# A change to a kernel

A Trainium2 kernel in raw Bass. Each change is traced through the code before it is run; then its result is given, and at the end why.

## The inputs

From the reference program:

~~~python
kernel_name = 'mk_seq_postln_d1_jaxref_r8_41ce86'
_drawn_inputs = setup_inputs
def setup_inputs(seed: int=0):
    np.random.seed(seed)
    _w = jnp.asarray
    def _L0_attn_setup():
        import jax, jax.numpy as jnp
        import numpy as np
        HEADS = 16
        DIM_HEAD = 64
        B, T, C = (4, 256, 128)
        def apply_rope(x):
            d = x.shape[-1]
            seq_len = x.shape[1]
            inv_freq = 1.0 / 10000.0 ** (jnp.arange(0, d, 2, dtype=jnp.float32) / d)
            pos = jnp.arange(seq_len, dtype=jnp.float32)
            ang = pos[:, None] * inv_freq[None, :]
            sin = jnp.sin(ang)[None]
            cos = jnp.cos(ang)[None]
            x1, x2 = (x[..., 0::2], x[..., 1::2])
            rot = jnp.stack([x1 * cos - x2 * sin, x1 * sin + x2 * cos], axis=-1)
            return rot.reshape(x.shape)
        key = jax.random.key(seed)
        ks = jax.random.split(key, 6)
        inner = HEADS * DIM_HEAD
        w = 0.02
        return {'x': jax.random.normal(ks[0], (B, T, C), dtype=jnp.float32), 'Wq': jax.random.normal(ks[1], (C, inner), dtype=jnp.float32) * w, 'Wk': jax.random.normal(ks[2], (C, inner), dtype=jnp.float32) * w, 'Wv': jax.random.normal(ks[3], (C, inner), dtype=jnp.float32) * w, 'Wo': jax.random.normal(ks[4], (inner, C), dtype=jnp.float32) * w, 'bo': jnp.zeros((C,), dtype=jnp.float32)}
    _L0_attn_in = _L0_attn_setup()
    def _L0_ffn_setup():
        import jax, jax.numpy as jnp
        import numpy as np
        B, S, H, E, K, I = (4, 256, 128, 8, 2, 512)
        GATE_EPS = 1e-06
        LN_EPS = 1e-05
        key = jax.random.key(seed)
        k0, k1, k2, k3 = jax.random.split(key, 4)
        x = jax.random.normal(k0, (B, S, H), jnp.float32)
        gate_w = jax.random.normal(k1, (E, H), jnp.float32) * np.float32(np.sqrt(2.0 / (H + E)))
        expert_bias = jnp.zeros((E,), jnp.float32)
        w_up = jax.random.normal(k2, (E, I, H), jnp.float32) * np.float32(np.sqrt(2.0 / (H + I)))
        w_down = jax.random.normal(k3, (E, H, I), jnp.float32) * np.float32(np.sqrt(2.0 / (H + I)))
        return {'x': x, 'gate_w': gate_w, 'expert_bias': expert_bias, 'w_up': w_up, 'w_down': w_down}
    _L0_ffn_in = _L0_ffn_setup()
    _d = {'L0_attn_x': _L0_attn_in['x'], 'L0_attn_Wq': _L0_attn_in['Wq'], 'L0_attn_Wk': _L0_attn_in['Wk'], 'L0_attn_Wv': _L0_attn_in['Wv'], 'L0_attn_Wo': _L0_attn_in['Wo'], 'L0_attn_bo': _L0_attn_in['bo'], 'L0_ffn_gate_w': _L0_ffn_in['gate_w'], 'L0_ffn_expert_bias': _L0_ffn_in['expert_bias'], 'L0_ffn_w_up': _L0_ffn_in['w_up'], 'L0_ffn_w_down': _L0_ffn_in['w_down']}
    _x0 = _d['L0_attn_x']
    _d['L0_attn_x'] = jax.random.normal(jax.random.fold_in(jax.random.key(seed), 1), (8, 512, 128), dtype=_x0.dtype)
    del _x0
    return _d
def setup_inputs(seed=0):
    import zlib
    import numpy as np
    out = dict(_drawn_inputs(seed))
    spreads = {'L0_attn_bo': (0.0, 0.1), 'L0_ffn_expert_bias': (0.0, 0.1)}
    factors = {'L0_attn_Wq': 8.0, 'L0_attn_Wk': 8.0}
    for name, (base, spread) in spreads.items():
        noise = np.random.default_rng([zlib.crc32(name.encode()), seed]).standard_normal(out[name].shape)
        drawn = base * np.exp(spread * noise) if base else spread * noise
        out[name] = jnp.asarray(drawn.astype(out[name].dtype))
    for name, factor in factors.items():
        out[name] = (out[name] * factor).astype(out[name].dtype)
    return out
~~~

## The kernel

This version passes the check below. Parts that the changes do not touch are left out, as marked.

~~~python
import concourse.bass as bass
from concourse import mybir
from contextlib import ExitStack
F32 = mybir.dt.float32
F32R = mybir.dt.float32r
ALU = mybir.AluOpType
ACT = mybir.ActivationFunctionType
AX = mybir.AxisListType
P = 128
B, T, C = 8, 512, 128
D = 64
HEADS = 16
PAIRS = HEADS // 2
E, I = 8, 512
QB = T // P
NT = B * QB
IB = I // P
UNITS = B * PAIRS
BLK = 2 * QB
ORDER = [(0, 3), (1, 3), (0, 2), (1, 2), (0, 0), (1, 0), (0, 1), (1, 1)]
GROUPS = [[3], [2, 0], [1]]
FIRST_OF = [0, 2, 6]
DONE_BY = [2, 6, 8]
VS = 4
K = 2
TILES = (B * T * K + E * (P - 1)) // P + 1
TILES += -TILES % 4
REGION = B * T + P
SPARE = E * REGION
Y0 = TILES * P
ROW = C + 2
XT = 4
LN_EPS = 1e-5
SEED, LOGITS_READ, SHIFTED, CHOSEN, RANKS_READ, SLOTS, ROUTE = 5, 6, 8, 19, 24, 32, 32
STATS_AT, NORM_AT, TURN_AT, LOGITS_AT, PICK_AT, CHOOSE_AT, PLACE_AT = 1, 2, 3, 4, 5, 6, 7
POOL_SET = 13
MAGIC = 1.5 * 2.0 ** 23
I32 = mybir.dt.int32
GATE_EPS = 1e-6
ROOT_SEED = float(0x5F3759DF)
NEWTON = 3
NEG = -3.0e38
HUGE = 3.0e38
def build_block(nc, xT_h, x_h, wqk_h, wv_h, wo_h, bo_h, cos_h, sin_h, gate_h, ebias_h, wup_h, wdown_h, xrows, yrows, out_h):
    ctx = ExitStack()
    with ctx:
        def sb(name, shape, dtype=F32):
            return ctx.enter_context(nc.sbuf_tensor(name, shape, dtype))
        def ps(name, shape=(P, 512)):
            return ctx.enter_context(nc.psum_tensor(name, list(shape), F32))
        def sem(name):
            return ctx.enter_context(nc.semaphore(name))
# ... lines 53 to 68 left out
        pad_rows = sb("pad_rows", [P, ROW])
        x_acc = sb("x_acc", [P, NT, C])
        x_next = sb("x_next", [P, T])
        x_cur = sb("x_cur", [P, T])
        x_hi, x_lo = sb("x_hi", [P, T], F32R), sb("x_lo", [P, T], F32R)
        wqk = sb("wqk", [P, PAIRS // 2, 2, 4 * P], F32R)
        wv = sb("wv", [P, PAIRS, P])
        wo = [sb(f"wo{i}", [P, C]) for i in range(2)]
        qT = [sb(f"qT{i}", [P, T]) for i in range(2)]
        kT = [sb(f"kT{i}", [P, T]) for i in range(2)]
        V = [sb(f"V{i}", [P, QB, P]) for i in range(VS)]
        PT = [sb(f"PT{i}", [P, 2, QB, T]) for i in range(2)]
        OT = [sb(f"OT{i}", [P, T]) for i in range(2)]
        Sm_of = {3: sb("Sm3", [P, 2, T]), 2: sb("Sm2", [P, 2, 3 * P]), 0: sb("Sm0", [P, 2, P]), 1: sb("Sm1", [P, 2, 2 * P])}
# ... lines 83 to 91 left out
        rstd, var_eps, root_t = (sb(n, [P, QB]) for n in ("rstd", "var_eps", "root_t"))
        half_bits = sb("half_bits", [P, QB], I32)
        x1T = sb("x1T", [P, T])
        lg, wt, w2, cc, slots_f = (sb(n, [P, QB, E]) for n in ("lg", "wt", "w2", "cc", "slots_f"))
        chosen = sb("chosen", [P, K, QB, E])
        placed = sb("placed", [P, K, QB, E])
        m1, m2, s1, den = (sb(n, [P, QB]) for n in ("m1", "m2", "s1", "den"))
# ... lines 99 to 110 left out
        tile_expert = sb("tile_expert", [1, TILES], I32)
        tile_row = sb("tile_row", [1, TILES], I32)
        pad_at = sb("pad_at", [1, E], I32)
        wup = sb("wup", [P, E * I])
        wdown = sb("wdown", [P, E * IB, C])
        xt = [sb(f"xt{i}", [P, ROW]) for i in range(XT)]
        xT = [sb(f"xT{i}", [P, P]) for i in range(2)]
        w_tile = [sb(f"w_tile{i}", [P, I]) for i in range(2)]
        hT = [sb(f"hT{i}", [P, I]) for i in range(2)]
        w_stage = [w_tile[0], w_tile[1], hT[0], hT[1]]
# ... lines 121 to 129 left out
        SB = [ps(f"SB{i}") for i in range(4)]
        TB = ps("TB", (P, 2, 512))
        AB = ps("AB")
        OB = ps("OB")
        XB, HB, FB = [AB, SB[3]], SB[0:2], [OB, SB[2]]
        consts_in = sem("consts_in")
        x_in = sem("x_in")
        x0_in, wv_in, x_next_in = sem("x0_in"), sem("wv_in"), sem("x_next_in")
        wqk_in = [sem(f"wqk_in{i}") for i in range(PAIRS // 2)]
        w_high, w_split = sem("w_high"), sem("w_split")
        x_high, x_split, x_moved = sem("x_high"), sem("x_split"), sem("x_moved")
        wo_in = [sem("wo_in0"), sem("wo_in1")]
        pool_set = sem("pool_set")
        q_proj, k_proj, v_proj = sem("q_proj"), sem("k_proj"), sem("v_proj")
        q_read, k_read = sem("q_read"), sem("k_read")
        q_mul, k_mul = sem("q_mul"), sem("k_mul")
        q_ready, k_ready, v_ready = sem("q_ready"), sem("k_ready"), sem("v_ready")
# ... lines 147 to 150 left out
        y_read = sem("y_read")
        transposed = sem("transposed")
        pt_ready = sem("pt_ready")
        pv_done = sem("pv_done")
# ... lines 155 to 170 left out
        w_in = sem("w_in")
# ... lines 172 to 186 left out
        def x_tile(b, i):
            return x_acc[:, bass.ds(b * QB + i, 1), :].rearrange("p a c -> p (a c)")
        def y_buf(b):
            flat = PT[b // 4][:, :, :, :].rearrange("p h b q -> p (h b q)")
            n = QB * K * C
            return flat[:, (b % 4) * n:(b % 4 + 1) * n].rearrange("p (t c) -> p t c", t=QB)
        block = ctx.enter_context(nc.Block())
        def wait(eng, semaphore, count):
            if not isinstance(count, int) or count > 0:
                eng.wait_ge(semaphore, count)
        def last_batch(batch):
            return batch == B - 1
        def attention_units(emit):
            for u in range(UNITS):
                emit(u, u % 2, u % PAIRS, u // PAIRS, u == 0, u == UNITS - 1)
# ... lines 202 to 209 left out
        def norm_order(delay):
            pairs = [((0, k), (1, k - 1)) if delay == 1 else ((1, k - 2), (0, k)) for k in range(B + 2)]
            return [(n, b) for pair in pairs for n, b in pair if 0 <= b < B]
        def gathered(n, b):
            return norm_order(1).index((n, b)) + 1
        def scaled(n, b):
            return norm_order(2).index((n, b)) + 1
        @block.sync
        def _(sp):
            def attention_loads(u, p, n, batch, first, last):
                if first:
                    sp.dma_start(x_cur[:, :], xT_h[:, 0:T]).then_inc(x0_in, 16)
                    for i in range(PAIRS // 2):
                        sp.dma_start(w_stage[i][:, :], wqk_h[:, i * 4 * P:(i + 1) * 4 * P]).then_inc(wqk_in[i], 16)
                        if i == 0:
                            for dst, src in ((cos_t, cos_h), (sin_t, sin_h), (bo_t, bo_h), (gate_t, gate_h), (ebias_t, ebias_h)):
                                sp.dma_start(dst[:, :], src).then_inc(consts_in, 16)
                            sp.dma_start(wv[:, :, :], wv_h.rearrange("c (p n) -> c p n", p=PAIRS)).then_inc(wv_in, 16)
                if n == 0 and not last_batch(batch):
                    wait(sp, x_moved, batch)
                    wait(sp, x_split, batch)
                    sp.dma_start(x_next[:, :], xT_h[:, bass.ds(batch * T + T, T)]).then_inc(x_next_in, 16)
                wait(sp, y_done, u - 1)
                sp.dma_start(wo[p][:, :], wo_h[bass.ds((u % PAIRS) * P, P), :]).then_inc(wo_in[p], 16)
                if first:
                    sp.dma_start(x_acc[:, :, :], x_h.rearrange("(t p) c -> p t c", p=P)).then_inc(x_in, 16)
                if isinstance(u, int) and u == 1:
                    sp.dma_start(wup[:, :], wup_h).then_inc(w_in, 16)
                    sp.dma_start(wdown[:, :, :], wdown_h).then_inc(w_in, 16)
                    sp.wait_ge(pad_set, 1)
                    sp.dma_start(xrows[SPARE:SPARE + P, :], pad_rows[:, :]).then_inc(spare_sent, 16)
                if n == TURN_AT and batch > 0:
                    copy_rows(batch - 1)
            def copy_rows(b):
                sp.wait_ge(x1_ready, (QB + 1) * (b + 1))
                sp.dma_start(pay[b % 2][:, :, 1, 0:C], pay[b % 2][:, :, 0, 0:C]).then_inc(pay_copied, 16)
                sp.dma_start(x_acc[:, b * QB:b * QB + QB, :], pay[b % 2][:, :, 0, 0:C]).then_inc(x1_kept, 16)
            attention_units(attention_loads)
            copy_rows(B - 1)
            sp.wait_ge(pads_ready, 1)
            for e in range(E):
                row = sp.value_load(pad_at[0:1, e:e + 1], min_val=0, max_val=SPARE)
                sp.dma_start(xrows[bass.ds(row, P), :], pad_rows[:, :]).then_inc(pads_sent, 16)
            for i in range(2):
                sp.wait_ge(rows_sent[i], 16 * QB * K * B // 2)
            sp.wait_ge(pads_sent, 16 * E)
            sp.wait_ge(spare_sent, 16)
            sp.wait_ge(tables_ready, 1)
            def tile_loads(t, s, first, last):
                wait(sp, x_tr, t - XT + 1)
                wait(sp, meta_taken, t - XT + 1)
                row = sp.value_load(tile_row[0:1, bass.ds(t, 1)], min_val=0, max_val=SPARE)
                sp.dma_start(xt[s][:, :], xrows[bass.ds(row, P), :]).then_inc(xt_in[s], 16)
            tiles(sp, tile_loads)
            for s in range(XT):
                sp.wait_ge(ys_sent[s], 16 * (TILES // XT))
            y_v = yrows[Y0:Y0 + B * T * K, :].rearrange("(t p k) c -> p t (k c)", p=P, k=K)
            for b in range(B):
                sp.dma_start(y_buf(b), y_v[:, QB * b:QB * b + QB, :]).then_inc(y_in[b], 16)
            out_v = out_h.rearrange("(t p) c -> p t c", p=P)
            for b in range(B):
                sp.wait_ge(normed2, scaled(1, b))
                sp.wait_ge(last_normed, b + 1)
                sp.dma_start(out_v[:, QB * b:QB * b + QB, :], f_acc[:, QB * b:QB * b + QB, :]).then_inc(out_sent, 16)
            sp.wait_ge(out_sent, 16 * B)
        @block.gpsimd
        def _(pool):
# ... lines 277 to 297 left out
            def rotate_q(u, p):
                pool.wait_ge(q_read, u + 1)
                nc.gpsimd.tensor_tensor(q_rot[:, :], q_rot[:, :], sin_t[:, :], ALU.mult).then_inc(q_mul, 1)
                wait(pool, scored, BLK * (u - 1))
                pool.wait_ge(q_mul, u + 1)
                nc.gpsimd.tensor_tensor(qT[p][:, :], q_cos[:, :], q_rot[:, :], ALU.add).then_inc(q_ready, 1)
            def rotate_k(u, p):
                pool.wait_ge(k_read, u + 1)
                nc.gpsimd.tensor_tensor(k_rot[:, :], k_rot[:, :], sin_t[:, :], ALU.mult).then_inc(k_mul, 1)
                wait(pool, scored, BLK * (u - 1))
                pool.wait_ge(k_mul, u + 1)
                nc.gpsimd.tensor_tensor(kT[p][:, :], k_cos[:, :], k_rot[:, :], ALU.add).then_inc(k_ready, 1)
            def split_weights(i):
                pool.wait_ge(wqk_in[i], 16)
                nc.gpsimd.tensor_copy(wqk[:, i, 0, :], w_stage[i][:, :]).then_inc(w_high, 1)
                pool.wait_ge(w_high, i + 1)
                nc.gpsimd.tensor_tensor(wqk[:, i, 1, :], w_stage[i][:, :], wqk[:, i, 0, :], ALU.subtract).then_inc(w_split, 1)
            def norm_x1(b):
                pool.wait_ge(routed, ROUTE * b + SEED)
                wait(pool, rows_sent[b % 2], 16 * QB * K * (b // 2))
                for i in range(NEWTON):
                    done = NEWTON * 4 * b + 4 * i
                    wait(pool, refined, done)
                    nc.gpsimd.tensor_tensor(root_t[:, :], rstd[:, :], rstd[:, :], ALU.mult).then_inc(refined, 1)
                    pool.wait_ge(refined, done + 1)
                    nc.gpsimd.tensor_tensor(root_t[:, :], root_t[:, :], var_eps[:, :], ALU.mult).then_inc(refined, 1)
                    pool.wait_ge(refined, done + 2)
                    nc.gpsimd.tensor_scalar(root_t[:, :], root_t[:, :], -0.5, 1.5, ALU.mult, ALU.add).then_inc(refined, 1)
                    pool.wait_ge(refined, done + 3)
                    nc.gpsimd.tensor_tensor(rstd[:, :], rstd[:, :], root_t[:, :], ALU.mult).then_inc(refined, 1)
                pool.wait_ge(refined, NEWTON * 4 * (b + 1))
                for i in range(QB):
                    nc.gpsimd.tensor_scalar(pay[b % 2][:, i, 0, 0:C], x_acc[:, b * QB + i, :], mv[:, i, 0:1], rstd[:, i:i + 1],
                                            ALU.subtract, ALU.mult).then_inc(x1_ready, 1)
                nc.gpsimd.tensor_copy(pay[b % 2][:, :, :, C + 1], row_id[:, b * QB:b * QB + QB, :]).then_inc(x1_ready, 1)
            def rows_ready(b):
                pool.wait_ge(routed, ROUTE * b + SLOTS)
                pool.wait_ge(pay_copied, 16 * (b + 1))
            def send_row(b, choice):
                i, k = choice // K, choice % K
                nc.gpsimd.indirect_dma_start(
                    out=xrows, out_offset=bass.IndirectOffsetOnAxis(ap=slot[b % 2][:, k, i:i + 1], axis=0),
                    in_=pay[b % 2][:, i, k, :], in_offset=None).then_inc(rows_sent[b % 2], 16)
            def split_x(batch, u):
                pool.wait_ge(x_high, batch + 1)
                nc.gpsimd.tensor_tensor(x_lo[:, :], x_next[:, :], x_hi[:, :], ALU.subtract).then_inc(x_split, 1)
            def attention(u, p, n, batch, first, last):
                if n == PAIRS - 2 and not last_batch(batch):
                    split_x(batch, u)
                if not last:
                    rotate_k(u + 1, 1 - p)
                if batch > 0 and n == NORM_AT:
                    norm_x1(batch - 1)
                if batch > 1:
                    if n == 0:
                        rows_ready(batch - 2)
                    send_row(batch - 2, n)
                if not (last_batch(batch) and n >= PAIRS - 2):
                    rotate_q(u + 2, p)
                if 2 <= u < 2 + PAIRS // 2:
                    pool.wait_ge(q_ready, u + 3)
                    split_weights(u - 2)
            rotate_q(0, 0)
            rotate_q(1, 1)
            attention_units(attention)
            rows_ready(B - 2)
# ... lines 364 to 378 left out
            def sum_choices(b):
                y = y_buf(b)
                pool.wait_ge(y_in[b], 16)
                nc.gpsimd.tensor_tensor(f_acc[:, QB * b:QB * b + QB, :], y[:, :, 0:C], y[:, :, C:K * C],
                                        ALU.add).then_inc(y_summed, 1)
            def norm_last(b):
                i = QB * b + QB - 1
                pool.wait_ge(factors_ready, scaled(1, b))
                nc.gpsimd.tensor_scalar(f_acc[:, i, :], f_acc[:, i, :], mv2[:, 1, i, 0:1], rstd2[:, 1, i:i + 1],
                                        ALU.subtract, ALU.mult).then_inc(last_normed, 1)
# ... lines 389 to 395 left out
        def _(pe):
            def project(bank, n, which, batch):
                at = (n % 2) * 2 * P + which * P
                if isinstance(batch, int) and batch == 0:
                    return nc.tensor.matmul(bank[:, :], w_stage[n // 2][:, at:at + P], x_cur[:, :], start=True, stop=True)
                high, low = (wqk[:, n // 2, i, at:at + P] for i in range(2))
                nc.tensor.matmul(bank[:, :], high, x_hi[:, :], start=True, stop=False)
                nc.tensor.matmul(bank[:, :], low, x_hi[:, :], start=False, stop=False)
                return nc.tensor.matmul(bank[:, :], high, x_lo[:, :], start=False, stop=True)
            def project_q(u, n, batch):
                if isinstance(batch, int) and batch == 0:
                    pe.wait_ge(wqk_in[n // 2], 16)
                    pe.wait_ge(x0_in, 16)
                elif n == 0:
                    pe.wait_ge(w_split, PAIRS // 2)
                    pe.wait_ge(x_split, batch)
                if isinstance(u, int) and u == 1:
                    pe.wait_ge(q_read, 1)
                else:
                    wait(pe, v_ready, u)
                project(AB, n, 0, batch).then_inc(q_proj, 1)
            def project_k(u, n, batch, bank=AB):
                if bank is AB:
                    pe.wait_ge(q_read, u + 1)
                project(bank, n, 1, batch).then_inc(k_proj, 1)
            def project_v(u, n, batch, bank=AB):
                if u == 0:
                    pe.wait_ge(wv_in, 16)
                if bank is AB:
                    pe.wait_ge(k_read, u + 1)
                if n == 0:
                    wait(pe, x_moved, batch)
                for kb in range(QB):
                    last = nc.tensor.matmul(bank[:, kb * P:kb * P + P], x_cur[:, kb * P:kb * P + P],
                                            wv[:, n, :], start=True, stop=True)
                last.then_inc(v_proj, 1)
            def score(u, p, group):
                for i, qb in enumerate(GROUPS[group]):
                    at = 3 * P * i
                    for h in range(2):
                        half = slice(D * h, D * h + D)
                        nc.tensor.matmul(SB[2 * (group % 2) + h][:, at:at + (qb + 1) * P], qT[p][half, qb * P:qb * P + P],
                                         kT[p][half, 0:(qb + 1) * P], start=True, stop=True).then_inc(scored, 1)
            def transpose(u, p, group):
                pe.wait_ge(exped, BLK * u + DONE_BY[group])
                if group == 2:
                    wait(pe, y_read, 2 * u)
                else:
                    wait(pe, pt_ready, 3 * u + (group if group else -1))
                for i, qb in enumerate(GROUPS[group]):
                    for h in range(2):
                        j = ORDER.index((h, qb))
                        for kb in range(qb + 1):
                            if group == 2:
                                bank = SB[2][:, (2 * h + kb) * P:(2 * h + kb + 1) * P]
                            else:
                                bank = TB[:, h, (3 * i + kb) * P:(3 * i + kb + 1) * P]
                            last = nc.tensor.transpose(bank, Pr[j][:, kb * P:kb * P + P], ident[:, :])
                last.then_inc(transposed, 1)
            def attend(u, p, n):
                pe.wait_ge(v_ready, u + 1)
                wait(pe, o_ready, u)
                for kb in reversed(range(QB)):
                    if kb > 0:
                        pe.wait_ge(pt_ready, 3 * u + QB - kb)
                    for h in range(2):
                        last = nc.tensor.matmul(OB[D * h:D * h + D, kb * P:T], V[n % VS][:, kb, D * h:D * h + D],
                                                PT[p][:, h, kb, kb * P:T], start=(kb == QB - 1), stop=(kb == 0),
                                                skip_group_check=True)
                last.then_inc(pv_done, 1)
            def project_out(u, p):
                pe.wait_ge(wo_in[p], 16 * (u // 2 + 1))
# ... lines 468 to 474 left out
            def transpose_x1(b, outputs):
                pe.wait_ge(x1_ready, (QB + 1) * (b + 1))
                pe.wait_ge(o_ready, outputs)
                for i in range(QB):
                    last = nc.tensor.transpose(OB[:, i * P:i * P + P], pay[b % 2][:, i, 0, 0:C], ident[:, :])
                last.then_inc(x1_tr, 1)
# ... lines 481 to 487 left out
            def rank(b, outputs):
# ... lines 489 to 491 left out
                nc.tensor.matmul(OB[:, 0:QB * E], before_t[:, :], flat, start=True, stop=True)
                nc.tensor.matmul(OB[:, QB * E:2 * QB * E], ones_t[:, :], flat, start=True, stop=True).then_inc(ranked, 1)
            def attention(u, p, n, batch, first, last):
                if first:
                    project_q(0, 0, 0)
                    project_k(0, 0, 0, SB[2])
                    project_v(0, 0, 0, SB[3])
                    project_q(1, 1, 0)
                    pe.wait_ge(pool_set, POOL_SET)
                following = ((n + 1) % PAIRS, batch + 1 if n == PAIRS - 1 else batch)
                second = ((n + 2) % PAIRS, batch + 1 if n >= PAIRS - 2 else batch)
                pe.wait_ge(q_ready, u + 1)
                pe.wait_ge(k_ready, u + 1)
                wait(pe, maxed, BLK * u)
                score(u, p, 0)
                if not first:
                    transpose(u - 1, 1 - p, 1)
                if not last:
                    project_k(u + 1, *following)
                if not first:
                    transpose(u - 1, 1 - p, 2)
                    if batch > 0 and n == TURN_AT + 1:
                        pe.wait_ge(x1T_ready, batch)
                    if batch > 0 and n == LOGITS_AT + 1:
                        pe.wait_ge(routed, ROUTE * (batch - 1) + LOGITS_READ)
                    if batch > 0 and n == CHOOSE_AT + 1:
                        pe.wait_ge(routed, ROUTE * (batch - 1) + RANKS_READ)
                    attend(u - 1, 1 - p, (n - 1) % PAIRS)
                if first:
                    pe.wait_ge(k_read, 1)
                    pe.wait_ge(v_ready, 1)
                else:
                    wait(pe, y_read, 2 * (u - 1))
                    pe.wait_ge(pt_ready, 3 * u)
                score(u, p, 1)
                pe.wait_ge(maxed, BLK * u + DONE_BY[0])
                score(u, p, 2)
                if not last:
                    project_v(u + 1, *following)
                if batch > 0 and n == TURN_AT:
                    transpose_x1(batch - 1, u)
                if batch > 0 and n == LOGITS_AT:
                    logits(batch - 1, u)
                if batch > 0 and n == CHOOSE_AT:
                    rank(batch - 1, u)
                transpose(u, p, 0)
                if not (last_batch(batch) and n >= PAIRS - 2):
                    project_q(u + 2, *second)
                if not first:
                    pe.wait_ge(maxed, BLK * u + DONE_BY[1])
                    project_out(u - 1, 1 - p)
# ... lines 543 to 554 left out
            def transpose_x(t, s):
                p = s % 2
                pe.wait_ge(xt_in[s], 16 * (t // XT + 1))
                nc.tensor.transpose(XB[p][:, 0:P], xt[s][:, 0:C], ident[:, :]).then_inc(x_tr, 1)
# ... lines 559 to 566 left out
            def down(t, s, e):
                p = s % 2
                pe.wait_ge(gelu_done, t + 1)
                wait(pe, y_ready, t - 1)
                for ib in range(IB):
                    last = nc.tensor.matmul(FB[p][:, 0:C], hT[p][:, ib * P:ib * P + P],
                                            wdown[:, bass.ds(e * IB + ib, 1), :].rearrange("p a c -> p (a c)"),
                                            start=(ib == 0), stop=(ib == IB - 1))
                last.then_inc(down_done, 1)
            def expert(t):
                return pe.value_load(tile_expert[0:1, bass.ds(t, 1)], min_val=0, max_val=E - 1)
            def ffn(t, s, first, last):
                if first:
                    pe.wait_ge(tables_ready, 1)
                    pe.wait_ge(w_in, 32)
                    pe.wait_ge(routed, ROUTE * B)
                    pe.wait_ge(y_read, 2 * UNITS)
                    pe.wait_ge(v_ready, UNITS)
                    transpose_x(0, 0)
                e = None if first else expert(t - 1)
                if not last:
# ... lines 588 to 592 left out
            down(TILES - 1, XT - 1, expert(TILES - 1))
        @block.scalar
        def _(act):
            def copy_v(u, n, bank=AB):
                act.wait_ge(v_proj, u + 1)
                wait(act, pv_done, u - VS + 1)
                nc.scalar.activation(V[n % VS][:, :, :], bank[:, :].rearrange("k (b f) -> k b f", b=QB), ACT.Copy).then_inc(v_ready, 1)
            def exp(u, p, j):
                g, (h, qb) = BLK * u + j, ORDER[j]
                group = [qb in members for members in GROUPS].index(True)
                act.wait_ge(maxed, g + 1)
                if j == FIRST_OF[group]:
                    wait(act, transposed, 3 * (u - 1) + group + 1)
                if j == 0:
                    wait(act, inverted, u - 1)
                n = (qb + 1) * P
                nc.scalar.activation(Pr[j][:, 0:n], Sm[j], ACT.Exp, bias=nmax[:, j:j + 1], scale=-1.0,
                                     accum_out=rsum[p][:, h * QB + qb:h * QB + qb + 1]).then_inc(exped, 1)
            def copy_pt(u, p, group):
                act.wait_ge(transposed, 3 * u + group + 1)
                if group == 0:
                    wait(act, pv_done, u - 1)
                for i, qb in enumerate(GROUPS[group]):
                    if group == 2:
                        source = SB[2][:, :].rearrange("k (h b q) -> k h b q", h=2, q=P)
                    else:
                        source = TB[:, :, 3 * P * i:(3 * i + qb + 1) * P].rearrange("k h (b q) -> k h b q", q=P)
                    last = nc.scalar.activation(PT[p][:, :, 0:qb + 1, qb * P:qb * P + P], source, ACT.Copy)
                last.then_inc(pt_ready, 1)
            def copy_o(u, p):
                act.wait_ge(pv_done, u + 1)
                wait(act, y_done, u - 1)
                nc.scalar.activation(OT[p][:, :], OB[:, :], ACT.Copy).then_inc(o_ready, 1)
            def copy_x1T(b):
                act.wait_ge(x1_tr, b + 1)
                nc.scalar.activation(x1T[:, :], OB[:, :], ACT.Copy).then_inc(x1T_ready, 1)
            def exp_logits(b):
                act.wait_ge(routed, ROUTE * b + SHIFTED)
                nc.scalar.activation(wt[:, :, :], lg[:, :, :], ACT.Exp).then_inc(gate_exp, 1)
            def attention(u, p, n, batch, first, last):
                if first:
                    copy_v(0, 0, SB[3])
                else:
                    copy_pt(u - 1, 1 - p, 1)
                    copy_pt(u - 1, 1 - p, 2)
                if n == PAIRS - 2 and not last_batch(batch):
                    act.wait_ge(x_next_in, 16 * (batch + 1))
                    act.wait_ge(k_proj, u + 2)
                    nc.scalar.activation(x_hi[:, :], x_next[:, :], ACT.Copy).then_inc(x_high, 1)
                exp(u, p, 0)
                exp(u, p, 1)
                if n == PAIRS - 1 and not last:
                    act.wait_ge(v_proj, u + 1)
                    nc.scalar.activation(x_cur[:, :], x_next[:, :], ACT.Copy).then_inc(x_moved, 1)
                if not first:
                    copy_o(u - 1, 1 - p)
                exp(u, p, 2)
                if not last:
                    copy_v(u + 1, n + 1)
                exp(u, p, 3)
                copy_pt(u, p, 0)
                exp(u, p, 4)
                exp(u, p, 5)
                if batch > 0 and n == TURN_AT:
                    copy_x1T(batch - 1)
                exp(u, p, 6)
                exp(u, p, 7)
                if batch > 0 and n == PICK_AT:
                    exp_logits(batch - 1)
# ... lines 662 to 669 left out
            def copy_xT(t, s):
                act.wait_ge(x_tr, t + 1)
                nc.scalar.activation(xT[s % 2][:, :], XB[s % 2][:, 0:P], ACT.Copy).then_inc(xT_ready, 1)
# ... lines 673 to 680 left out
            def root2_of(n, b):
                of = slice(QB * b, QB * b + QB)
                act.wait_ge(var2, gathered(n, b))
                nc.scalar.activation(sd2[:, n, of], mv2[:, n, of, 1], ACT.Sqrt, bias=eps_t[:, 0:1]).then_inc(root2, 1)
# ... lines 685 to 702 left out
            def done(ins):
                steps[0] += 1
                ins.then_inc(chain, 1)
                dve.wait_ge(chain, steps[0])
            swap = [i ^ 1 for i in range(32)]
            def rope_q(u):
                dve.wait_ge(q_proj, u + 1)
                wait(dve, q_ready, u)
                nc.vector.tensor_tensor(q_cos[:, :], AB[:, :], cos_t[:, :], ALU.mult)
                nc.vector.stream_shuffle(q_rot[:, :], AB[:, :], swap).then_inc(q_read, 1)
            def rope_k(u):
                dve.wait_ge(k_proj, u + 1)
                wait(dve, k_ready, u)
                nc.vector.tensor_tensor(k_cos[:, :], AB[:, :], cos_t[:, :], ALU.mult)
                nc.vector.stream_shuffle(k_rot[:, :], AB[:, :], swap).then_inc(k_read, 1)
# ... lines 718 to 751 left out
            def over_e(t):
                return t[:, :].unsqueeze(2).to_broadcast([P, QB, E])
            def over_t(t):
                return t[:, :].unsqueeze(1).to_broadcast([P, QB, E])
# ... lines 756 to 836 left out
            def attention(u, p, n, batch, first, last):
                if first:
                    dve.wait_ge(consts_in, 16 * 5)
                    rope_q(0)
                    first_k()
                    rope_q(1)
                    nc.vector.memset(eps_t[:, :], LN_EPS).then_inc(eps_set, 1)
                    dve.wait_ge(pool_set, POOL_SET)
                mask_max(u, 0)
                mask_max(u, 1)
                if batch > 0:
                    if n == STATS_AT:
                        normalize(batch - 1)
                    if n == PICK_AT:
                        pick_first(batch - 1)
                    if n == CHOOSE_AT:
                        pick_second(batch - 1)
                    if n == PLACE_AT:
                        place_rows(batch - 1)
                if not last:
                    rope_k(u + 1)
                for j in range(2, BLK):
                    mask_max(u, j)
                    if u == 1 and j < 2 + QB:
                        dve.wait_ge(x_in, 16)
                        part = x_acc[:, (j - 2) * NT // QB:(j - 1) * NT // QB, :]
                        nc.vector.tensor_tensor(part, part, bo_t[:, :].unsqueeze(1).to_broadcast([P, NT // QB, C]),
                                                ALU.add).then_inc(x_set, 1)
                if not (last_batch(batch) and n >= PAIRS - 2):
                    rope_q(u + 2)
                if batch > 0 and n == LOGITS_AT:
                    read_logits(batch - 1)
                if batch > 0 and n == CHOOSE_AT:
                    read_ranks(batch - 1)
                if not first:
                    scale_y(u - 1, 1 - p)
# ... lines 873 to 892 left out
            def by_expert(t):
                return t[0:1, 0:E].unsqueeze(1).to_broadcast([1, TILES, E])
            def by_tile(t):
                return t[0:1, :].unsqueeze(2).to_broadcast([1, TILES, E])
# ... lines 897 to 915 left out
            def take_expert(t, s):
                e = dve.value_load(tile_expert[0:1, bass.ds(t, 1)], min_val=0, max_val=E - 1)
                wait(dve, up_done, t - 1)
                nc.vector.tensor_copy(w_tile[s % 2][:, :], wup[:, bass.ds(e * I, I)]).then_inc(w_ready, 1)
# ... lines 920 to 929 left out
            def weight_y(t, s):
                dve.wait_ge(meta_taken, t + 1)
                dve.wait_ge(down_done, t + 1)
                nc.vector.tensor_scalar(ys[s][:, :], FB[s % 2][:, 0:C], y_weight[s][:, :], None, ALU.mult).then_inc(y_ready, 1)
# ... lines 934 to 945 left out
            def invert_root(n, b):
                of = slice(QB * b, QB * b + QB)
                dve.wait_ge(root2, gathered(n, b))
                nc.vector.reciprocal(rstd2[:, n, of], sd2[:, n, of]).then_inc(root_inverted, 1)
# ... lines 950 to 983 left out
def rope_tables():
# ... lines 985 to 988 left out
    cos = np.tile(np.repeat(np.cos(ang), 2, axis=0), (2, 1))
    sin = np.tile((np.sin(ang)[:, None, :] * sign).reshape(D, T), (2, 1))
    return np.ascontiguousarray(cos, np.float32), np.ascontiguousarray(sin, np.float32)
def kernel(**inputs):
# ... lines 993 to 1015 left out
    args = [nc.dram_tensor(k, v.shape, mybir.dt.from_np(v.dtype), kind="ExternalInput").ap() for k, v in arrays.items()]
    args.append(nc.dram_tensor("xrows", (SPARE + P, ROW), F32, kind="Internal").ap())
    args.append(nc.dram_tensor("yrows", (Y0 + B * T * K, C), F32, kind="Internal").ap())
    out = nc.dram_tensor("out_0", (B * T, C), F32, kind="ExternalOutput").ap()
# ... lines 1020 to 1023 left out
~~~

## The check

Each version is built for the chip and then run in the instruction-level simulator with its race detector on. The run must end, and the outputs must be finite and agree with the reference within bounds. A version can fail by a data race, a semaphore race, a deadlock, NaN or inf, wrong values, a read of memory that it has not written, or a refusal by the build. The simulator fills memory that was never written with NaN and refuses most reads of bytes that still belong to an earlier tile.

## Change 1, to the kernel above

~~~diff
--- before.py
+++ after.py
@@ -22,6 +22,7 @@
 FIRST_OF = [0, 2, 6]
 DONE_BY = [2, 6, 8]
 VS = 4
+VBLOCKS = B * PAIRS // VS * QB
 K = 2
 TILES = (B * T * K + E * (P - 1)) // P + 1
 TILES += -TILES % 4
@@ -32,6 +33,7 @@
 XT = 4
 LN_EPS = 1e-5
 SEED, LOGITS_READ, SHIFTED, CHOSEN, RANKS_READ, SLOTS, ROUTE = 5, 6, 8, 19, 24, 32, 32
+HIGH_AT, SPLIT_AT = 1, 3
 STATS_AT, NORM_AT, TURN_AT, LOGITS_AT, PICK_AT, CHOOSE_AT, PLACE_AT = 1, 2, 3, 4, 5, 6, 7
 POOL_SET = 13
 MAGIC = 1.5 * 2.0 ** 23
@@ -69,14 +71,14 @@
         pad_rows = sb("pad_rows", [P, ROW])
         x_acc = sb("x_acc", [P, NT, C])
         x_next = sb("x_next", [P, T])
-        x_cur = sb("x_cur", [P, T])
-        x_hi, x_lo = sb("x_hi", [P, T], F32R), sb("x_lo", [P, T], F32R)
+        x_hi, x_lo = ([sb(f"{n}{i}", [P, T], F32R) for i in range(2)] for n in ("x_hi", "x_lo"))
         wqk = sb("wqk", [P, PAIRS // 2, 2, 4 * P], F32R)
-        wv = sb("wv", [P, PAIRS, P])
+        wv = sb("wv", [P, PAIRS * P])
+        wv_parts = sb("wv_parts", [P, 2, PAIRS * P], F32R)
         wo = [sb(f"wo{i}", [P, C]) for i in range(2)]
         qT = [sb(f"qT{i}", [P, T]) for i in range(2)]
         kT = [sb(f"kT{i}", [P, T]) for i in range(2)]
-        V = [sb(f"V{i}", [P, QB, P]) for i in range(VS)]
+        V = sb("V", [P, 2, QB, VS * P])
         PT = [sb(f"PT{i}", [P, 2, QB, T]) for i in range(2)]
         OT = [sb(f"OT{i}", [P, T]) for i in range(2)]
         Sm_of = {3: sb("Sm3", [P, 2, T]), 2: sb("Sm2", [P, 2, 3 * P]), 0: sb("Sm0", [P, 2, P]), 1: sb("Sm1", [P, 2, 2 * P])}
@@ -92,6 +94,7 @@
         rstd, var_eps, root_t = (sb(n, [P, QB]) for n in ("rstd", "var_eps", "root_t"))
         half_bits = sb("half_bits", [P, QB], I32)
         x1T = sb("x1T", [P, T])
+        x_first = x1T
         lg, wt, w2, cc, slots_f = (sb(n, [P, QB, E]) for n in ("lg", "wt", "w2", "cc", "slots_f"))
         chosen = sb("chosen", [P, K, QB, E])
         placed = sb("placed", [P, K, QB, E])
@@ -111,7 +114,7 @@
         tile_expert = sb("tile_expert", [1, TILES], I32)
         tile_row = sb("tile_row", [1, TILES], I32)
         pad_at = sb("pad_at", [1, E], I32)
-        wup = sb("wup", [P, E * I])
+        wup = V[:, :, :, :].rearrange("p g b n -> p (g b n)")
         wdown = sb("wdown", [P, E * IB, C])
         xt = [sb(f"xt{i}", [P, ROW]) for i in range(XT)]
         xT = [sb(f"xT{i}", [P, P]) for i in range(2)]
@@ -131,13 +134,16 @@
         TB = ps("TB", (P, 2, 512))
         AB = ps("AB")
         OB = ps("OB")
+        def v_bank(block):
+            return [SB[3][:, :], TB[:, 0, :], TB[:, 1, :], OB[:, :]][block]
         XB, HB, FB = [AB, SB[3]], SB[0:2], [OB, SB[2]]
         consts_in = sem("consts_in")
         x_in = sem("x_in")
         x0_in, wv_in, x_next_in = sem("x0_in"), sem("wv_in"), sem("x_next_in")
+        wv_high, wv_split = sem("wv_high"), sem("wv_split")
         wqk_in = [sem(f"wqk_in{i}") for i in range(PAIRS // 2)]
         w_high, w_split = sem("w_high"), sem("w_split")
-        x_high, x_split, x_moved = sem("x_high"), sem("x_split"), sem("x_moved")
+        x_high, x_split = sem("x_high"), sem("x_split")
         wo_in = [sem("wo_in0"), sem("wo_in1")]
         pool_set = sem("pool_set")
         q_proj, k_proj, v_proj = sem("q_proj"), sem("k_proj"), sem("v_proj")
@@ -218,23 +224,24 @@
         def _(sp):
             def attention_loads(u, p, n, batch, first, last):
                 if first:
-                    sp.dma_start(x_cur[:, :], xT_h[:, 0:T]).then_inc(x0_in, 16)
+                    sp.dma_start(x_first[:, :], xT_h[:, 0:T]).then_inc(x0_in, 16)
                     for i in range(PAIRS // 2):
                         sp.dma_start(w_stage[i][:, :], wqk_h[:, i * 4 * P:(i + 1) * 4 * P]).then_inc(wqk_in[i], 16)
                         if i == 0:
                             for dst, src in ((cos_t, cos_h), (sin_t, sin_h), (bo_t, bo_h), (gate_t, gate_h), (ebias_t, ebias_h)):
                                 sp.dma_start(dst[:, :], src).then_inc(consts_in, 16)
-                            sp.dma_start(wv[:, :, :], wv_h.rearrange("c (p n) -> c p n", p=PAIRS)).then_inc(wv_in, 16)
+                            sp.dma_start(wv[:, :], wv_h).then_inc(wv_in, 16)
                 if n == 0 and not last_batch(batch):
-                    wait(sp, x_moved, batch)
+                    wait(sp, x_high, batch)
                     wait(sp, x_split, batch)
+                    if batch == 1:
+                        sp.wait_ge(v_proj, 3 * QB)
                     sp.dma_start(x_next[:, :], xT_h[:, bass.ds(batch * T + T, T)]).then_inc(x_next_in, 16)
                 wait(sp, y_done, u - 1)
                 sp.dma_start(wo[p][:, :], wo_h[bass.ds((u % PAIRS) * P, P), :]).then_inc(wo_in[p], 16)
                 if first:
                     sp.dma_start(x_acc[:, :, :], x_h.rearrange("(t p) c -> p t c", p=P)).then_inc(x_in, 16)
                 if isinstance(u, int) and u == 1:
-                    sp.dma_start(wup[:, :], wup_h).then_inc(w_in, 16)
                     sp.dma_start(wdown[:, :, :], wdown_h).then_inc(w_in, 16)
                     sp.wait_ge(pad_set, 1)
                     sp.dma_start(xrows[SPARE:SPARE + P, :], pad_rows[:, :]).then_inc(spare_sent, 16)
@@ -245,6 +252,8 @@
                 sp.dma_start(pay[b % 2][:, :, 1, 0:C], pay[b % 2][:, :, 0, 0:C]).then_inc(pay_copied, 16)
                 sp.dma_start(x_acc[:, b * QB:b * QB + QB, :], pay[b % 2][:, :, 0, 0:C]).then_inc(x1_kept, 16)
             attention_units(attention_loads)
+            sp.wait_ge(pv_done, UNITS)
+            sp.dma_start(wup, wup_h).then_inc(w_in, 16)
             copy_rows(B - 1)
             sp.wait_ge(pads_ready, 1)
             for e in range(E):
@@ -312,6 +321,12 @@
                 nc.gpsimd.tensor_copy(wqk[:, i, 0, :], w_stage[i][:, :]).then_inc(w_high, 1)
                 pool.wait_ge(w_high, i + 1)
                 nc.gpsimd.tensor_tensor(wqk[:, i, 1, :], w_stage[i][:, :], wqk[:, i, 0, :], ALU.subtract).then_inc(w_split, 1)
+            def split_values(i):
+                half = slice(i * VS * P, (i + 1) * VS * P)
+                pool.wait_ge(wv_in, 16)
+                nc.gpsimd.tensor_copy(wv_parts[:, 0, half], wv[:, half]).then_inc(wv_high, 1)
+                pool.wait_ge(wv_high, i + 1)
+                nc.gpsimd.tensor_tensor(wv_parts[:, 1, half], wv[:, half], wv_parts[:, 0, half], ALU.subtract).then_inc(wv_split, 1)
             def norm_x1(b):
                 pool.wait_ge(routed, ROUTE * b + SEED)
                 wait(pool, rows_sent[b % 2], 16 * QB * K * (b // 2))
@@ -340,12 +355,13 @@
                     in_=pay[b % 2][:, i, k, :], in_offset=None).then_inc(rows_sent[b % 2], 16)
             def split_x(batch, u):
                 pool.wait_ge(x_high, batch + 1)
-                nc.gpsimd.tensor_tensor(x_lo[:, :], x_next[:, :], x_hi[:, :], ALU.subtract).then_inc(x_split, 1)
+                nc.gpsimd.tensor_tensor(x_lo[(batch + 1) % 2][:, :], x_next[:, :], x_hi[(batch + 1) % 2][:, :],
+                                        ALU.subtract).then_inc(x_split, 1)
             def attention(u, p, n, batch, first, last):
-                if n == PAIRS - 2 and not last_batch(batch):
-                    split_x(batch, u)
                 if not last:
                     rotate_k(u + 1, 1 - p)
+                if n == SPLIT_AT and not last_batch(batch):
+                    split_x(batch, u)
                 if batch > 0 and n == NORM_AT:
                     norm_x1(batch - 1)
                 if batch > 1:
@@ -357,6 +373,8 @@
                 if 2 <= u < 2 + PAIRS // 2:
                     pool.wait_ge(q_ready, u + 3)
                     split_weights(u - 2)
+                if 2 + PAIRS // 2 <= u < 4 + PAIRS // 2:
+                    split_values(u - 2 - PAIRS // 2)
             rotate_q(0, 0)
             rotate_q(1, 1)
             attention_units(attention)
@@ -397,11 +415,11 @@
             def project(bank, n, which, batch):
                 at = (n % 2) * 2 * P + which * P
                 if isinstance(batch, int) and batch == 0:
-                    return nc.tensor.matmul(bank[:, :], w_stage[n // 2][:, at:at + P], x_cur[:, :], start=True, stop=True)
+                    return nc.tensor.matmul(bank[:, :], w_stage[n // 2][:, at:at + P], x_first[:, :], start=True, stop=True)
                 high, low = (wqk[:, n // 2, i, at:at + P] for i in range(2))
-                nc.tensor.matmul(bank[:, :], high, x_hi[:, :], start=True, stop=False)
-                nc.tensor.matmul(bank[:, :], low, x_hi[:, :], start=False, stop=False)
-                return nc.tensor.matmul(bank[:, :], high, x_lo[:, :], start=False, stop=True)
+                nc.tensor.matmul(bank[:, :], high, x_hi[batch % 2][:, :], start=True, stop=False)
+                nc.tensor.matmul(bank[:, :], low, x_hi[batch % 2][:, :], start=False, stop=False)
+                return nc.tensor.matmul(bank[:, :], high, x_lo[batch % 2][:, :], start=False, stop=True)
             def project_q(u, n, batch):
                 if isinstance(batch, int) and batch == 0:
                     pe.wait_ge(wqk_in[n // 2], 16)
@@ -411,23 +429,38 @@
                     pe.wait_ge(x_split, batch)
                 if isinstance(u, int) and u == 1:
                     pe.wait_ge(q_read, 1)
-                else:
-                    wait(pe, v_ready, u)
+                elif u < 2 + VBLOCKS - QB:
+                    wait(pe, v_ready, QB + u - 1)
+                elif u > 1:
+                    pe.wait_ge(k_read, u)
                 project(AB, n, 0, batch).then_inc(q_proj, 1)
             def project_k(u, n, batch, bank=AB):
                 if bank is AB:
                     pe.wait_ge(q_read, u + 1)
                 project(bank, n, 1, batch).then_inc(k_proj, 1)
-            def project_v(u, n, batch, bank=AB):
-                if u == 0:
-                    pe.wait_ge(wv_in, 16)
-                if bank is AB:
-                    pe.wait_ge(k_read, u + 1)
-                if n == 0:
-                    wait(pe, x_moved, batch)
-                for kb in range(QB):
-                    last = nc.tensor.matmul(bank[:, kb * P:kb * P + P], x_cur[:, kb * P:kb * P + P],
-                                            wv[:, n, :], start=True, stop=True)
+            def project_v(block, bank=None):
+                group, i = block // QB, block % QB
+                tokens = slice(i * P, i * P + P)
+                pairs = slice(group % 2 * VS * P, (group % 2 + 1) * VS * P)
+                if bank is None:
+                    bank = AB[:, :]
+                    pe.wait_ge(k_read, block - QB + 2)
+                if group < 3:
+                    x = x_first
+                    if block == 0:
+                        pe.wait_ge(wv_in, 16)
+                    if group == 2:
+                        x = x_next
+                        pe.wait_ge(x_next_in, 16)
+                    last = nc.tensor.matmul(bank, x[:, tokens], wv[:, pairs], start=True, stop=True)
+                else:
+                    if i == 0:
+                        pe.wait_ge(x_split, group // 2)
+                        pe.wait_ge(wv_split, 2)
+                    high, low = x_hi[group // 2 % 2][:, tokens], x_lo[group // 2 % 2][:, tokens]
+                    nc.tensor.matmul(bank, high, wv_parts[:, 0, pairs], start=True, stop=False)
+                    nc.tensor.matmul(bank, high, wv_parts[:, 1, pairs], start=False, stop=False)
+                    last = nc.tensor.matmul(bank, low, wv_parts[:, 0, pairs], start=False, stop=True)
                 last.then_inc(v_proj, 1)
             def score(u, p, group):
                 for i, qb in enumerate(GROUPS[group]):
@@ -439,7 +472,7 @@
             def transpose(u, p, group):
                 pe.wait_ge(exped, BLK * u + DONE_BY[group])
                 if group == 2:
-                    wait(pe, y_read, 2 * u)
+                    wait(pe, y_read, 2 * u - 1)
                 else:
                     wait(pe, pt_ready, 3 * u + (group if group else -1))
                 for i, qb in enumerate(GROUPS[group]):
@@ -453,13 +486,13 @@
                             last = nc.tensor.transpose(bank, Pr[j][:, kb * P:kb * P + P], ident[:, :])
                 last.then_inc(transposed, 1)
             def attend(u, p, n):
-                pe.wait_ge(v_ready, u + 1)
+                pe.wait_ge(v_ready, QB * (u // VS + 1))
                 wait(pe, o_ready, u)
                 for kb in reversed(range(QB)):
                     if kb > 0:
                         pe.wait_ge(pt_ready, 3 * u + QB - kb)
                     for h in range(2):
-                        last = nc.tensor.matmul(OB[D * h:D * h + D, kb * P:T], V[n % VS][:, kb, D * h:D * h + D],
+                        last = nc.tensor.matmul(OB[D * h:D * h + D, kb * P:T], V[:, u // VS % 2, kb, u % VS * P + D * h:u % VS * P + D * h + D],
                                                 PT[p][:, h, kb, kb * P:T], start=(kb == QB - 1), stop=(kb == 0),
                                                 skip_group_check=True)
                 last.then_inc(pv_done, 1)
@@ -495,8 +528,9 @@
                 if first:
                     project_q(0, 0, 0)
                     project_k(0, 0, 0, SB[2])
-                    project_v(0, 0, 0, SB[3])
                     project_q(1, 1, 0)
+                    for block in range(QB):
+                        project_v(block, v_bank(block))
                     pe.wait_ge(pool_set, POOL_SET)
                 following = ((n + 1) % PAIRS, batch + 1 if n == PAIRS - 1 else batch)
                 second = ((n + 2) % PAIRS, batch + 1 if n >= PAIRS - 2 else batch)
@@ -519,15 +553,15 @@
                     attend(u - 1, 1 - p, (n - 1) % PAIRS)
                 if first:
                     pe.wait_ge(k_read, 1)
-                    pe.wait_ge(v_ready, 1)
+                    pe.wait_ge(v_ready, QB)
                 else:
                     wait(pe, y_read, 2 * (u - 1))
                     pe.wait_ge(pt_ready, 3 * u)
                 score(u, p, 1)
                 pe.wait_ge(maxed, BLK * u + DONE_BY[0])
                 score(u, p, 2)
-                if not last:
-                    project_v(u + 1, *following)
+                if u < VBLOCKS - QB:
+                    project_v(QB + u)
                 if batch > 0 and n == TURN_AT:
                     transpose_x1(batch - 1, u)
                 if batch > 0 and n == LOGITS_AT:
@@ -581,7 +615,7 @@
                     pe.wait_ge(w_in, 32)
                     pe.wait_ge(routed, ROUTE * B)
                     pe.wait_ge(y_read, 2 * UNITS)
-                    pe.wait_ge(v_ready, UNITS)
+                    pe.wait_ge(v_ready, VBLOCKS)
                     transpose_x(0, 0)
                 e = None if first else expert(t - 1)
                 if not last:
@@ -593,10 +627,12 @@
             down(TILES - 1, XT - 1, expert(TILES - 1))
         @block.scalar
         def _(act):
-            def copy_v(u, n, bank=AB):
-                act.wait_ge(v_proj, u + 1)
-                wait(act, pv_done, u - VS + 1)
-                nc.scalar.activation(V[n % VS][:, :, :], bank[:, :].rearrange("k (b f) -> k b f", b=QB), ACT.Copy).then_inc(v_ready, 1)
+            def copy_v(block, bank=None):
+                group, i = block // QB, block % QB
+                act.wait_ge(v_proj, block + 1)
+                if i == 0:
+                    wait(act, pv_done, VS * (group - 1))
+                nc.scalar.activation(V[:, group % 2, i, :], AB[:, :] if bank is None else bank, ACT.Copy).then_inc(v_ready, 1)
             def exp(u, p, j):
                 g, (h, qb) = BLK * u + j, ORDER[j]
                 group = [qb in members for members in GROUPS].index(True)
@@ -631,24 +667,22 @@
                 nc.scalar.activation(wt[:, :, :], lg[:, :, :], ACT.Exp).then_inc(gate_exp, 1)
             def attention(u, p, n, batch, first, last):
                 if first:
-                    copy_v(0, 0, SB[3])
+                    for block in range(QB):
+                        copy_v(block, v_bank(block))
                 else:
                     copy_pt(u - 1, 1 - p, 1)
                     copy_pt(u - 1, 1 - p, 2)
-                if n == PAIRS - 2 and not last_batch(batch):
-                    act.wait_ge(x_next_in, 16 * (batch + 1))
-                    act.wait_ge(k_proj, u + 2)
-                    nc.scalar.activation(x_hi[:, :], x_next[:, :], ACT.Copy).then_inc(x_high, 1)
                 exp(u, p, 0)
                 exp(u, p, 1)
-                if n == PAIRS - 1 and not last:
-                    act.wait_ge(v_proj, u + 1)
-                    nc.scalar.activation(x_cur[:, :], x_next[:, :], ACT.Copy).then_inc(x_moved, 1)
                 if not first:
                     copy_o(u - 1, 1 - p)
+                if n == HIGH_AT and not last_batch(batch):
+                    act.wait_ge(x_next_in, 16 * (batch + 1))
+                    wait(act, k_proj, PAIRS * batch)
+                    nc.scalar.activation(x_hi[(batch + 1) % 2][:, :], x_next[:, :], ACT.Copy).then_inc(x_high, 1)
                 exp(u, p, 2)
-                if not last:
-                    copy_v(u + 1, n + 1)
+                if u < VBLOCKS - QB:
+                    copy_v(QB + u)
                 exp(u, p, 3)
                 copy_pt(u, p, 0)
                 exp(u, p, 4)
~~~

### Trace

1. The hunks in diff order.
 - Constants: `VBLOCKS = 8*8//4*4 = 64`, `HIGH_AT, SPLIT_AT = 1, 3`.
 - SBUF: `x_cur` goes, `x_hi`/`x_lo` become pairs, `wv` is flat, `wv_parts` is new (F32R), `V` becomes one [P,2,4,512] tensor.
 - Aliases: `x_first = x1T`, `wup` is a view of `V`.
 - PSUM: `v_bank` gives SB[3], TB half 0, TB half 1, OB.
 - Semaphores: `wv_high`, `wv_split` added, `x_moved` removed.
 - SP: loads into `x_first`, flat `wv`, `x_next` waits changed, `wup` load moved after the attention loop behind `pv_done`.
 - Pool: `split_values` added, `split_x` moved to n == 3.
 - PE: `project` picks `x_hi[batch % 2]`; `project_q` waits changed; `project_v` works by block; `transpose` group 2 wait is `2 * u - 1`; `attend` indexes the new `V`; the opening order and the `ffn` wait change.
 - ACT: `copy_v` by block, `x_hi` copy at n == 1, `x_cur` copy removed.

2. Space. Per partition: `x_cur` -2048, the `x_hi`/`x_lo` pairs +4096, `wv_parts` +8192, `V` 8192 to 16384, `wup` -16384. Net growth is 2048 bytes. The full total needs omitted allocations and cannot be formed; growth is small.

3. Layout of V. Block = 4*group + i. The output is `x[:, tokens].T @ wv[:, pairs]`, 128 tokens by 512 columns, one fp32 bank. It lands in `V[:, group % 2, i, :]`. `attend` reads `V[:, u // VS % 2, kb, u % VS * P + D*h : ...]`. For u = 6: group 1, column 256, and pair 6 is columns 768 to 895 of `wv`, which is 512 + 256. The indices agree.

4. V reuse. Does group g overwrite data still read? It replaces group g-2, whose last unit is 4g-5. `wait(act, pv_done, VS * (group - 1))` asks for 4g-4 finished units, which covers it. `attend(4g-5)` is queued in unit 4g-4 before `project_v(4g)`, so this wait can be met. The `wup` load waits for `pv_done` 64, after all V reads; `w_in` still reaches 32 from two DMAs.

5. x buffers. `x_hi[(b+1) % 2]` at n == 1 was last read for batch b-1. `wait(act, k_proj, PAIRS * batch)` covers q and k; the last V block of batch b-1 is 8b-1, queued in unit 8b-5, before `project_k(8b-1)` in unit 8b-2. The Trainium skill's TensorE page states that matmuls start and complete in program order, so that is ordered. For `x_next`, group 2 (blocks 8 to 11) reads batch 1's data, and SP waits `v_proj` 12 before batch 2's load. `x_first` is last read by `project_k(7)` in unit 6, while `copy_x1T(0)` comes at unit 11 behind `x1_tr`. All closed.

6. Split weights. `split_values` runs at u = 6 and 7; block 12 is queued in unit 8 and waits `wv_split` 2 and `x_split` 1. Pool's work in units 6 and 7 needs nothing from PE units after 7. The operands are F32R on both sides of each matmul, written by ACT Copy or Pool operations as `wqk` and `x_hi` are. No cycle here.

7. AB hand-off in the steady state. `project_v(QB + u)` waits `k_read` block - 4 + 2 = u + 2, matching `project_k(u + 1)`. Then `project_q(u + 2)` with argument w = u + 2 waits `v_ready` QB + w - 1. For u = 0, w = 2: the count is 5, blocks 0 to 4, and block 4 was just projected. For u = 30, w = 32: 35, block 34. For w = 61: 64, block 63. For w = 62 and 63 the branch `elif u > 1: pe.wait_ge(k_read, u)` waits 62 and 63, satisfied by `rope_k(61)` and `rope_k(62)`. Correct for w of 2 and above.

8. Opening calls. Does the same formula hold for arguments 0 and 1? PE starts with `project_q(0, 0, 0)`. Inside, batch is 0, so it waits `wqk_in[0]` 16 and `x0_in` 16, both fed by SP's first DMAs. Next, `if isinstance(u, int) and u == 1` is false for u = 0. The next test, `elif u < 2 + VBLOCKS - QB`, is 0 < 62, true. It executes `wait(pe, v_ready, QB + u - 1)`, which is `wait(pe, v_ready, 3)`. The helper skips only counts of 0 or less, so `pe.wait_ge(v_ready, 3)` is emitted. The replaced line gave `wait(pe, v_ready, 0)`, which emitted nothing.

9. Who could raise `v_ready` to 3? The printed increment is in ACT's `copy_v`, first for block 0: `act.wait_ge(v_proj, block + 1)`, thus `v_proj` 1. `v_proj` is incremented by the last matmul of `project_v`. The first `project_v` is in `for block in range(QB)`, on the same PE stream, after `project_q(0)`, `project_k(0)` and `project_q(1)`. PE is stopped on its first projection, so no V block is ever projected, `v_proj` stays 0, ACT stays at `v_proj` 1, and `v_ready` stays 0. The cycle is PE on ACT on PE, with no dependence on timing.

10. Could anything loosen it? DVE waits in `rope_q(0)` for `q_proj` 1, and Pool in `rotate_q(0, 0)` for `q_read` 1; both depend on PE. Omitted functions such as `first_k` follow `rope_q(0)` on DVE, so they cannot run either. The waits are explicit in raw code and nothing reorders them.

11. Remaining places, briefly. The opening banks SB[3], TB and OB are protected before reuse by `pe.wait_ge(v_ready, QB)`. SB[2] for k is protected by `k_read` 1. The `y_read` count of `2 * u - 1` rests on `project_out` and `scale_y`, partly left out, and is left open; it lies beyond the stall.

12. Weighing. The data layout and the reuse guards traced above hold. The guard on the first q projection asks for three V copies that can come only after it, on every schedule. The possible `y_read` fault is never reached. The forecast is a hang at the first TensorE projection.

Verdict before the run: it deadlocks (chance of passing: 2 in 100).

### Result

The version deadlocked.

~~~text
DeadlockException: Deadlock detected!
simulate(): machine quiescent with 38 timeline(s) still parked — deadlock:
  core 0 I-1886: parked on SemWait { wait: SyncWait { sync_type: semaphore, id: 127, ant_name: Some("v_ready"), wait_mode: sem_ge_imm, wait_value: Some(3), wait_reg: None }, receive_overhead_ns: 29 }
  core 0 I-638: parked on SemWait { wait: SyncWait { sync_type: semaphore, id: 121, ant_name: Some("q_read"), wait_mode: sem_ge_imm, wait_value: Some(1), wait_reg: None }, receive_overhead_ns: 35 }
  core 0 I-71: parked on SemWait { wait: SyncWait { sync_type: semaphore, id: 137, ant_name: Some("y_done"), wait_mode: sem_ge_imm, wait_value: Some(1), wait_reg: None }, receive_overhead_ns: 0 }
[cut]
~~~

## Trying a fix

Steps 8 and 9 found this fault: the first line's `v_ready` wait for 3 is `QB + u - 1` at u = 0, and the `q_read` wait for 1 fits Pool stalled behind it. A lower bound of 2 on that branch frees the opening call.

~~~diff
--- before.py
+++ after.py
@@ -430,5 +430,5 @@
                 if isinstance(u, int) and u == 1:
                     pe.wait_ge(q_read, 1)
-                elif u < 2 + VBLOCKS - QB:
+                elif 2 <= u < 2 + VBLOCKS - QB:
                     wait(pe, v_ready, QB + u - 1)
                 elif u > 1:
~~~

With u = 0 both later branches are false, so the first projection into the unused bank AB emits no bank wait; u = 1 keeps `q_read` 1, and u from 2 to 61 keeps its V count. No memory is added. The risk is a fault hidden behind the stall, chiefly the `2 * u - 1` count on `y_read`, which is sound if `scale_y` reads SB[2] first, as is likely. The remaining hand-offs traced above balance, so a pass is expected. Chance of passing: 83 in 100.

The patched version passed the check.

The run confirms that the bound of 2 removes the hang and that no second fault showed in the simulator; the patched version was not run on a chip. The patch cures the fault and gives up no part of the change: the first projection into `AB` has no earlier user to wait for. The forecast's reading of `scale_y`, that it reads `SB[2]` first, is a guess at left-out lines; no run tested the `2 * u - 1` hunk alone.

## Why change 1 failed

The deciding rule comes from the code: a wait must not need an increment that can follow only it. Before the change, the count at this call was `u`, which is 0, and the helper emits nothing for 0.

On a chip the failing version would hang too (not run); the Trainium skill's page "Debugging Trainium Hangs" lists unsatisfiable semaphore waits as a cause.

The trace in hindsight. The forecast was right, and by the true cause. Step 8 decided it by evaluating the new branch at the opening call, and step 9 closed the cycle; both hold. Recounted and found to hold: 2048 bytes of net growth, the 0 < 62 test, `v_ready` 5 for `u` = 2 and 64 for `u` = 61, and `k_read` for 62 and 63.

Step 11 left the changed `wait(pe, y_read, 2 * u - 1)` open because `project_out` and `scale_y` are partly or wholly left out. The patched version keeps that line, so in the simulator it meets no failure; this settles nothing for the chip. Step 10 mentions the left-out `first_k`, but its point rests on the printed `rope_q(0)` before it.

To carry over. When a wait's count is rewritten as an offset formula in the unit number, evaluate it at every call, the opening calls of the first unit included, and check that any count above 0 can be reached by increments that do not themselves come after that wait.
